# A change to a kernel

A Trainium2 kernel in raw Bass. Each change is traced through the code before it is run; then its result is given, and at the end why.

## The inputs

From the reference program:

~~~python
kernel_name = 'mk_macaron_d2_jaxref_r8_e40b61'
~~~

The reference program's inputs, by name, type and shape:

~~~text
L0_attn_x: float32 [4, 1024, 128]
L0_attn_wq: float32 [128, 16, 64]
L0_attn_bq: float32 [16, 64]
L0_attn_wk: float32 [128, 16, 64]
L0_attn_bk: float32 [16, 64]
L0_attn_wv: float32 [128, 16, 64]
L0_attn_bv: float32 [16, 64]
L0_attn_wo: float32 [16, 64, 128]
L0_attn_bo: float32 [128]
L0_ffn_Wq: float32 [128, 128]
L0_ffn_Wk_c: float32 [128, 32]
L0_ffn_Wv_c: float32 [128, 32]
L0_ffn_Wk: float32 [32, 128]
L0_ffn_Wv: float32 [32, 128]
L0_ffn_Wo: float32 [128, 128]
L0_ffn_W_shared_in: float32 [128, 512]
L0_ffn_W_shared_out: float32 [256, 128]
L0_ffn_W1_shared: float32 [128, 512]
L0_ffn_W2_experts: float32 [8, 256, 128]
L0_ffn_Wg_gate: float32 [128, 2]
L0_ffn_We_gate: float32 [128, 8]
L0_ffn_group_bias: float32 [2]
L0_ffn_expert_bias: float32 [8]
L0_ffn_norm1_w: float32 [128]
L0_ffn_norm2_w: float32 [128]
L1_attn_W_qkv: float32 [128, 3072]
L1_attn_b_qkv: float32 [3072]
L1_attn_W_out: float32 [1024, 128]
L1_attn_b_out: float32 [128]
L1_ffn_gate_w: float32 [14, 128]
L1_ffn_w1: float32 [14, 128, 256]
L1_ffn_b1: float32 [14, 256]
L1_ffn_w2: float32 [14, 256, 128]
L1_ffn_b2: float32 [14, 128]
~~~

## The kernel

This version passes the check below. Parts that the changes do not touch are left out, as marked.

~~~python
from contextlib import ExitStack
from itertools import count
import numpy as np
import concourse.bass as bass
from concourse import mybir
F32 = mybir.dt.float32
BF16 = mybir.dt.bfloat16
ALU = mybir.AluOpType
ACT = mybir.ActivationFunctionType
AX = mybir.AxisListType
P = 128
BATCH, SEQ, D = 4, 1024, 128
TOKENS = BATCH * SEQ
BT = 512
# ... lines 15 to 19 left out
GH = 4
NG = H0 // GH
# ... lines 22 to 25 left out
VW = 32
KT = SEQ // P
HID, E0, EPG = 256, 8, 4
GA = 2
H1, HD = 16, 64
NP = H1 // 2
# ... lines 32 to 34 left out
class Chain:
    def __init__(self, engine, sem, start=0):
        self.engine, self.sem, self.start, self.n = engine, sem, start, 0
    def tick(self, ins):
        ins.then_inc(self.sem, 1)
# ... lines 40 to 47 left out
def build(nc, a, out, upto=99):
    with ExitStack() as ctx:
        X = ctx.enter_context(nc.sbuf_tensor("X", [P, NT + TPB, D], F32))
# ... lines 51 to 53 left out
        PS = ctx.enter_context(nc.psum_tensor("PS", [P, 8, BT], F32))
# ... lines 55 to 75 left out
STAGES = count()
def stage(nc, ctx):
    number = next(STAGES)
# ... lines 79 to 81 left out
    def sem(name):
        if not sems:
            ctx.callback(clear)
        sems.append(nc.alloc_semaphore(f"{name}_{number}"))
# ... lines 86 to 90 left out
def start(nc, a, g):
    X, IDN, PW = g["X"], g["IDN"], g["PW"]
# ... lines 93 to 105 left out
def finish(nc, g, out):
    X = g["X"]
# ... lines 108 to 115 left out
def layernorm(nc, g):
    X, XN, XNT, IDN, PS, PW = (g[k] for k in ("X", "XN", "XNT", "IDN", "PS", "PW"))
    with ExitStack() as ctx:
# ... lines 119 to 128 left out
        with nc.Block() as block:
# ... lines 130 to 150 left out
            def _(pool):
                with pool.Fori(0, NBLK // 2) as it:
                    for u in range(2):
                        n = 2 * it + u
                        pool.wait_ge(s_mv, TPB * n + TPB)
                        pool.tensor_tensor(ve[:, u, :], mv[:, u, :, 1], eps[:, :], ALU.add).then_inc(s_ve, 1)
# ... lines 157 to 179 left out
def rope_project(nc, a, g):
    XNT, IDN, PS = g["XNT"], g["IDN"], g["PS"]
    DC = a["L0_ffn_Wk_c"].shape[1]
    with ExitStack() as ctx:
# ... lines 184 to 193 left out
        qk = sb("rp_qk", [P, 2, BT])
# ... lines 195 to 200 left out
        with nc.Block() as block:
# ... lines 202 to 248 left out
            def _(dve):
# ... lines 250 to 259 left out
                with dve.Fori(0, BATCH) as b:
                    for u in range(2):
# ... lines 262 to 269 left out
                        dve.tensor_tensor(qk[:, :, :], t1[:, :, :], t2[:, :, :], ALU.add).then_inc(s_qk, 1)
# ... lines 271 to 277 left out
            def _(act):
                with act.Fori(0, BATCH) as b:
                    for u in range(2):
# ... lines 281 to 289 left out
                        act.activation(parts[:, u, 0, :, :], qk[:, :, :], ACT.Copy).then_inc(s_h, 1)
                        act.wait_ge(s_qk, 2 * n + 2)
                        act.activation(parts[:, u, 1, :, :], res[:, :, :], ACT.Copy).then_inc(s_h, 1)
def rope_attention(nc, a, g):
    IDN, PS, QK, V, O = (g[k] for k in ("IDN", "PS", "QK", "V", "O"))
    ITERS = BATCH * NG
    STEPS = HALVES * KT
    PH = GH // 2
    TILES = PH * KT * HALVES
    LOADS = PH * (PARTS + 1)
    LATE = 3
    REST = [(1, c) for c in range(TILES // 2, TILES)]
    FIRST = [(0, c) for c in range(TILES)]
    BEGIN = [(1, c) for c in range(TILES // 2)]
    PRO = FIRST + BEGIN[:LATE] + [("turn", 0)] + BEGIN[LATE:]
    RING = REST + FIRST[:LATE] + [("turn", 1)] + FIRST[LATE:] + BEGIN[:LATE] + [("turn", 0)] + BEGIN[LATE:]
    assert len(RING) % 3 == 0
    with ExitStack() as ctx:
        sb, sem = stage(nc, ctx)
        Q = sb("ra_q", [P, 2, GH, SEQ], BF16)
        K = sb("ra_k", [P, 2, GH, SEQ], BF16)
# ... lines 311 to 320 left out
        s_mr = [[sem(f"ra_max_rows{p}_{u}") for u in range(2)] for p in range(2)]
# ... lines 322 to 333 left out
        with nc.Block() as block:
            @block.sync
            def _(sp):
# ... lines 337 to 347 left out
                def max_rows(ready, pair, u):
                    sp.wait_ge(s_mp, ready)
                    for i in range(PARTS):
                        sp.dma_start(Q[KMAX + i:KMAX + i + 1, u, PH * pair:PH * (pair + 1), :].rearrange(
                            "o j (t p) -> o (j t) p", p=P), mp[:, pair, u, i, :]).then_inc(s_mr[pair][u], 16)
# ... lines 353 to 369 left out
                sp.wait_ge(s_mr[0][0], 16 * PARTS * (ITERS // 2 + 1))
            @block.gpsimd
            def _(pool):
                def store(n, h, pairs=(0, 1)):
                    pool.wait_ge(s_of, 2 * n + h + 1)
                    for pair in pairs:
                        rows, half = slice(VW * PH * pair, VW * PH * (pair + 1)), (pair + h + 1) % 2
                        pool.dma_start(O[n + (1 if pair < h else 0), rows, half * BT:(half + 1) * BT],
                                       ot[rows, h, :]).then_inc(s_os[h], 16)
# ... lines 379 to 383 left out
                pool.wait_ge(s_os[0], 32 * (ITERS + 1))
                pool.wait_ge(s_os[1], 32 * ITERS + 16)
            @block.tensor
            def _(pe):
                def ring(number, place, use, n2, u):
                    if not isinstance(number, int) or number >= 3:
                        pe.wait_ge(s_max, number - 2)
                    if use[0] == "turn":
                        pe.wait_ge(s_mx, n2)
                        pe.transpose(PS[0:PH * KT, 5 + place % 3, 0:P], m[:, use[1], :], IDN[:, :]).then_inc(s_tile, 1)
                    else:
                        pair, c = use
                        j, t, h = PH * pair + c // (KT * HALVES), c // HALVES % KT, c % HALVES
                        pe.matmul(PS[:, 5 + place % 3, :], Q[0:KMAX, u, j, t * P:(t + 1) * P],
                                  K[0:KMAX, u, j, h * BT:(h + 1) * BT], start=True, stop=True).then_inc(s_tile, 1)
# ... lines 399 to 421 left out
                with pe.Fori(0, ITERS // 2) as it:
                    for u in range(2):
                        n = 2 * it + u
                        done = 0
                        for s in range(STEPS):
                            for pair in range(2):
                                if s == KT * pair:
                                    pe.wait_ge(s_mr[pair][u], 16 * PARTS * (it + 1))
                                scores(n, s, pair, u)
                                upto = len(RING) * (2 * s + pair + 1) // (2 * STEPS)
                                while done < upto:
                                    use = RING[done]
                                    if use in (FIRST[0], BEGIN[0]):
                                        pe.wait_ge(s_qk[use[0]][1 - u], 16 * LOADS * (it + 1 + u))
                                    ring(len(PRO) + len(RING) * n + done, len(PRO) + done, use,
# ... lines 437 to 443 left out
                for s in range(KT):
                    scores(ITERS, s, 1, 0)
                    if s == 1:
                        pe.wait_ge(s_of, 2 * ITERS + 1)
                    weigh((s - 1) % STEPS, 0 if s else 1, (1,) if s else (0, 1))
                pe.wait_ge(s_exp[1], STEPS * ITERS + KT)
                weigh(KT - 1, 0, (1,))
            @block.scalar
            def _(act):
# ... lines 453 to 462 left out
                def output(n, h, rows=slice(0, P)):
                    act.wait_ge(s_pv, STEPS * n + KT * h + 2)
                    act.wait_ge(s_os[h], 32 * n)
                    act.activation(ot[rows, h, :], PS[rows, 4, :], ACT.Copy).then_inc(s_of, 1)
                act.wait_ge(s_set, SETS)
                values(0, 16)
                with act.Fori(0, ITERS // 2) as it:
                    for u in range(2):
                        n = 2 * it + u
                        for s in range(STEPS):
# ... lines 473 to 476 left out
                            if s == KT + 4:
                                values(1 - u, 16 * (it + 1 + u))
                for s in range(KT):
                    exps(ITERS, s, 1)
                    if s == 0:
                        output(ITERS, 0)
                output(ITERS, 1, slice(VW * PH, P))
            @block.vector
            def _(dve):
                dve.memset(Q[64:128, :, :, :], 0.0).then_inc(s_set, 1)
                dve.memset(K[64:96, :, :, :], 0.0).then_inc(s_set, 1)
                dve.memset(K[96:128, :, :, :], 1.0).then_inc(s_set, 1)
                dve.memset(Q[0:64, 1, PH:GH, :], 0.0).then_inc(s_set, 1)
                dve.memset(K[0:64, 1, PH:GH, :], 0.0).then_inc(s_set, 1)
# ... lines 491 to 495 left out
                def read(number, place, use, passes, u, rows):
                    bank = 5 + place % 3
                    dve.wait_ge(s_tile, number + 1)
                    if use[0] == "turn":
                        pair = use[1]
                        dve.tensor_scalar(nm[:, :], PS[0:PH * KT, bank, 0:P], -1.0, None, ALU.mult).then_inc(s_max, 1)
                        dve.wait_ge(s_max, number + 1)
                        dve.wait_ge(s_mr[pair][u], rows)
                        ch = Chain(dve, s_ch, 3 * passes)
                        ch.link(dve.tensor_copy(mp[:, pair, u, 0, :], nm[:, :]))
                        ch.link(dve.tensor_tensor(nr[:, :], nm[:, :], mp[:, pair, u, 0, :], ALU.subtract))
                        ch.link(dve.tensor_copy(mp[:, pair, u, 1, :], nr[:, :]))
                        dve.tensor_tensor(mp[:, pair, u, 2, :], nr[:, :], mp[:, pair, u, 1, :],
                                          ALU.subtract).then_inc(s_mp, 1)
                    else:
                        pair, c = use
                        dve.tensor_reduce(mh[:, pair, c // HALVES, c % HALVES:c % HALVES + 1], PS[:, bank, :],
                                          AX.X, ALU.max).then_inc(s_max, 1)
                        if c == TILES - 1:
                            dve.wait_ge(s_max, number + 1)
                            dve.tensor_reduce(m[:, pair, :], mh[:, pair, :, :], AX.X, ALU.max).then_inc(s_mx, 1)
                for i, use in enumerate(PRO):
                    read(i, i, use, 0, 0, 0)
                with dve.Fori(0, ITERS // 2) as it:
                    for u in range(2):
                        n = 2 * it + u
                        for i, use in enumerate(RING):
                            second = use == ("turn", 1)
                            read(len(PRO) + len(RING) * n + i, len(PRO) + i, use, 2 * n + (1 if second else 2),
                                 u if second else 1 - u, 16 * PARTS * (it if second else it + u))
def broadcast_rows(ap, parts, n):
    return bass.AP(ap.tensor, ap.offset, [[0, parts], [1, n]])
def top2(dve, ch, p, w, lower, t1, t2, rank, n, e):
# ... lines 529 to 533 left out
    ch.link(dve.tensor_tensor(t2, t2, bc(lower, [[0, n], [e, e], [1, e]]), ALU.mult))
    ch.link(dve.tensor_tensor(t1, t1, t2, ALU.add))
    ch.link(dve.tensor_reduce(rank, t1, AX.X, ALU.add))
# ... lines 537 to 545 left out
def attention_output(nc, a, g, LG):
    XN, XNT, IDN, PS, PW, O = (g[k] for k in ("XN", "XNT", "IDN", "PS", "PW", "O"))
    G = GA + E0
    with ExitStack() as ctx:
# ... lines 550 to 570 left out
        with nc.Block() as block:
# ... lines 572 to 615 left out
            def _(dve):
                dve.wait_ge(s_w, 96)
                heads = PS[:, 0:TPB, :].rearrange("p j (h c) -> p (j h) c", c=VW)
                with dve.Fori(0, BATCH) as b:
                    for u in range(2):
# ... lines 621 to 627 left out
                        dve.tensor_tensor(y[:, :, :], PS[:, 5, :].rearrange("p (j c) -> p j c", j=TPB),
                                          XN[:, bass.ds(TPB * n, TPB), :], ALU.add).then_inc(s_y, 1)
                        dve.wait_ge(s_ss, TPB * (n + 1))
                        dve.tensor_scalar(ms[:, :], ss[:, :], 1.0 / D, RMS_EPS, ALU.mult, ALU.add).then_inc(s_ms, 1)
# ... lines 632 to 636 left out
                        dve.tensor_tensor(LG[:, bass.ds(TPB * n, TPB), :],
                                          PS[:, 7, 0:TPB * G].rearrange("p (j c) -> p j c", j=TPB),
                                          bc(gb[:, :], [[0, TPB], [1, G]]), ALU.add).then_inc(s_lg, 1)
# ... lines 640 to 658 left out
def route0(nc, a, LG, W):
    with ExitStack() as ctx:
# ... lines 661 to 676 left out
        with nc.Block() as block:
# ... lines 678 to 687 left out
            def _(dve):
# ... lines 689 to 697 left out
                ch.tick(dve.tensor_reduce(gs[:, :], ge[:, :, :], AX.X, ALU.add))
                ch.tick(dve.tensor_reduce(es[:, :], ee[:, :, :], AX.X, ALU.add))
                ch.link(dve.tensor_tensor(mg[:, :, 1], ge[:, :, 1], ge[:, :, 0], ALU.is_gt))
                ch.tick(dve.tensor_scalar(mg[:, :, 0], mg[:, :, 1], -1.0, 1.0, ALU.mult, ALU.add))
# ... lines 702 to 709 left out
def experts0(nc, a, g, W):
    X, XN, XNT, PS, PW = (g[k] for k in ("X", "XN", "XNT", "PS", "PW"))
# ... lines 712 to 714 left out
    with ExitStack() as ctx:
# ... lines 716 to 729 left out
        s_w, s_up, s_sg, s_h, s_dn, s_sh, s_ac, s_y, s_ss, s_ms, s_r, s_z, s_n2 = (
            sem("e0_" + n) for n in ("weights", "up_done", "silu_done", "hidden", "down_done", "shared_done", "combined",
                                     "y_ready", "squares", "mean", "rms", "z_ready", "norm_halved"))
        with nc.Block() as block:
# ... lines 734 to 785 left out
            def _(dve):
# ... lines 787 to 789 left out
                with dve.Fori(0, NBLK) as n:
# ... lines 791 to 795 left out
                    for j in range(TPB):
                        for x in range(E0):
# ... lines 798 to 801 left out
                            dve.scalar_tensor_tensor(
                                acc[:, j, :], PS[:, x // EB, x % EB * D:(x % EB + 1) * D], W[:, TPB * n + j, x:x + 1],
                                acc[:, j, :] if x else XN[:, TPB * n + j, :], ALU.mult, ALU.add).then_inc(s_ac, 1)
                    dve.wait_ge(s_ac, E0 * TPB * (n + 1))
                    dve.wait_ge(s_sh, n + 1)
                    dve.tensor_tensor(y[:, :, :], PS[:, 2, :].rearrange("p (j c) -> p j c", j=TPB), acc[:, :, :],
                                      ALU.add).then_inc(s_y, 1)
                    dve.wait_ge(s_ss, TPB * (n + 1))
                    dve.tensor_scalar(ms[:, :], ss[:, :], 1.0 / D, RMS_EPS, ALU.mult, ALU.add).then_inc(s_ms, 1)
                    dve.wait_ge(s_r, n + 1)
                    for j in range(TPB):
                        dve.scalar_tensor_tensor(z[:, j, :], y[:, j, :], r[:, j:j + 1], n2[:, :],
                                                 ALU.mult, ALU.mult).then_inc(s_z, 1)
                    dve.wait_ge(s_z, TPB * (n + 1))
                    dve.tensor_tensor(X[:, bass.ds(TPB * n, TPB), :], X[:, bass.ds(TPB * n, TPB), :], z[:, :, :],
                                      ALU.add)
def linear_attention(nc, a, g):
    X, XNT, IDN, PS = (g[k] for k in ("X", "XNT", "IDN", "PS"))
    C = H1 * HD
    CB = C // BT
    PB = BT // P
    with ExitStack() as ctx:
# ... lines 824 to 831 left out
        rows = sb("la_rows", [P, NP // PB, VW])
# ... lines 833 to 848 left out
        (s_w, s_one, s_x, s_pj, s_rd, s_ex, s_re, s_km, s_kv, s_ks, s_kst, s_ksm, s_gm, s_g, s_q, s_eq, s_qm, s_dn, s_de,
         s_z, s_zb, s_zq, s_o, s_oT, s_t, s_add) = (sem("la_" + n) for n in (
             "weights", "ones", "x_ready", "projected", "psum_read", "exp_k", "relu_k", "k_ready", "kv_done", "kv_masked",
             "sums_turned", "sums_masked", "g_done", "g_copied", "q_done", "exp_relu_q", "q_ready", "denominators",
             "eps_added", "z_ready", "z_spread", "q_scaled", "output", "output_copied", "output_turned", "added"))
        with nc.Block() as block:
            @block.sync
            def _(sp):
# ... lines 857 to 866 left out
                sp.dma_start(rows[:, :, :], a["c_rows"]).then_inc(s_w, 16)
# ... lines 868 to 870 left out
            def _(pe):
                pe.wait_ge(s_w, 11 * 16)
                pe.wait_ge(s_one, 1)
                with pe.Fori(0, BATCH) as b:
                    pe.wait_ge(s_x, b + 1)
                    def project(t):
                        pe.wait_ge(s_rd, 2 * (KT * b + t))
                        for k, w in enumerate((wk, wv)):
# ... lines 879 to 907 left out
                    for c in range(HALVES):
# ... lines 909 to 919 left out
                        pe.wait_ge(s_z, n + 1)
# ... lines 921 to 935 left out
            def _(act):
                act.wait_ge(s_w, 11 * 16)
                with act.Fori(0, BATCH) as b:
# ... lines 939 to 949 left out
                    for c in range(HALVES):
                        n = HALVES * b + c
                        for p in range(NP):
# ... lines 953 to 955 left out
                            act.activation(eq[:, p % 2, :], PS[:, p % 2, :], ACT.Exp, bias=bq[:, p:p + 1]).then_inc(s_eq, 1)
                            act.activation(rq[:, p % 2, :], PS[:, p % 2, :], ACT.Relu, bias=bq[:, p:p + 1]).then_inc(s_eq, 1)
                        act.wait_ge(s_o, n + 1)
                        act.activation(oT[:, :], PS[:, 7, :], ACT.Identity, bias=bo[:, 0:1]).then_inc(s_oT, 1)
            @block.vector
            def _(dve):
                dve.memset(ones[:, :], 1.0).then_inc(s_one, 1)
                dve.wait_ge(s_w, 11 * 16)
                with dve.Fori(0, BATCH) as b:
                    for t in range(KT + 1):
                        i = KT * b + t
                        if t < KT:
                            dve.wait_ge(s_pj, 2 * i + 1)
                            dve.tensor_tensor(tk[:, t % 2, :].rearrange("p (k c) -> p k c", k=CB), PS[:, 0:CB, :],
                                              bkv[:, 0, :].rearrange("p (k c) -> p k c", k=CB), ALU.add).then_inc(s_rd, 1)
                            dve.wait_ge(s_pj, 2 * i + 2)
                            dve.wait_ge(s_kv, i - 1) if t >= 2 else dve.wait_ge(s_kv, KT * b)
                            dve.tensor_tensor(vt[:, t % 2, :].rearrange("p (k c) -> p k c", k=CB), PS[:, CB:2 * CB, :],
                                              bkv[:, 1, :].rearrange("p (k c) -> p k c", k=CB), ALU.add).then_inc(s_rd, 1)
                        if t:
                            dve.wait_ge(s_rd, 2 * i)
                            dve.wait_ge(s_re, i)
                            dve.scalar_tensor_tensor(km[:, (t - 1) % 2, :], ek[:, (t - 1) % 2, :], 1.0,
                                                     km[:, (t - 1) % 2, :], ALU.min, ALU.add).then_inc(s_km, 1)
# ... lines 980 to 984 left out
                    dve.tensor_tensor(ksm[:, :, :].rearrange("p (k q) c -> p k q c", q=PB),
                                      PS[:, 0, 0:NP * VW].rearrange("p (k q c) -> p k q c", q=PB, c=VW),
                                      bc(rows[:, :, :], [[VW, NP // PB], [0, PB], [1, VW]]), ALU.mult).then_inc(s_ksm, 1)
                    for c in range(HALVES):
                        n = HALVES * b + c
                        for p in range(NP):
# ... lines 991 to 993 left out
                            dve.scalar_tensor_tensor(qm[:, p, :], eq[:, p % 2, :], 1.0, rq[:, p % 2, :],
                                                     ALU.min, ALU.add).then_inc(s_qm, 1)
                        dve.wait_ge(s_dn, n + 1)
                        dve.tensor_scalar(de[:, :], PS[:, 4, :], LIN_EPS, None, ALU.add).then_inc(s_de, 1)
                        dve.wait_ge(s_de, n + 1)
                        dve.reciprocal(z[:, :], de[:, :]).then_inc(s_z, 1)
# ... lines 1000 to 1003 left out
                        dve.tensor_tensor(X[:, bass.ds(TPB * n, TPB), :], X[:, bass.ds(TPB * n, TPB), :],
                                          PS[:, 3, :].rearrange("p (j c) -> p j c", j=TPB), ALU.add).then_inc(s_add, 1)
# ... lines 1006 to 1013 left out
def gates1(nc, a, g, LG):
    XNT, IDN, PS = (g[k] for k in ("XNT", "IDN", "PS"))
    with ExitStack() as ctx:
# ... lines 1017 to 1020 left out
        s_w, s_t, s_g, s_x, s_l, s_r = (sem("g1_" + n) for n in ("weights", "turned", "gates", "x_ready", "logits", "read"))
        with nc.Block() as block:
# ... lines 1023 to 1027 left out
            def _(pe):
# ... lines 1029 to 1031 left out
                with pe.Fori(0, NBLK // 2) as it:
                    for u in range(2):
                        n = 2 * it + u
# ... lines 1035 to 1041 left out
            def _(act):
                act.wait_ge(s_t, 1)
                act.activation(gT[:, :], PS[:, 7, 0:E1], ACT.Copy).then_inc(s_g, 1)
                with act.Fori(0, NBLK // 2) as it:
                    for u in range(2):
                        n = 2 * it + u
# ... lines 1048 to 1050 left out
            def _(dve):
                dve.drain().then_inc(s_r, 1)
                with dve.Fori(0, NBLK // 2) as it:
                    for u in range(2):
                        n = 2 * it + u
# ... lines 1056 to 1058 left out
def route1(nc, a, LG, W):
    with ExitStack() as ctx:
# ... lines 1061 to 1070 left out
        with nc.Block() as block:
# ... lines 1072 to 1080 left out
            def _(dve):
# ... lines 1082 to 1086 left out
                ch.link(dve.tensor_reduce(gs[:, :], p[:, :, :], AX.X, ALU.add))
# ... lines 1088 to 1091 left out
                ch.link(dve.tensor_reduce(gs[:, :], W[:, :, :], AX.X, ALU.add))
# ... lines 1093 to 1095 left out
def experts1(nc, a, g, W):
    X, XN, XNT, PS = (g[k] for k in ("X", "XN", "XNT", "PS"))
    FT = F1 // P
    with ExitStack() as ctx:
# ... lines 1100 to 1109 left out
        with nc.Block() as block:
# ... lines 1111 to 1149 left out
            def _(act):
                act.wait_ge(s_w, 80)
                with act.Fori(0, NBLK) as n:
                    for e in range(E1):
                        i = E1 * n + e
                        act.wait_ge(s_dn, i - 1 if e >= 2 else E1 * n)
                        for f in range(FT):
                            act.wait_ge(s_up, FT * i + f + 1)
                            act.activation(hh[:, e % 2, f, :], PS[:, FT * (e % 2) + f, :], ACT.Gelu,
                                           bias=b1[:, e, f:f + 1]).then_inc(s_h, 1)
            @block.vector
            def _(dve):
                dve.wait_ge(s_w, 80)
                with dve.Fori(0, NBLK) as n:
                    for e in range(E1):
                        for k in range(2):
                            if k:
                                dve.wait_ge(s_dn, E1 * n + e + 1)
                            for j in range(TPB):
                                if e or k:
                                    dve.wait_ge(s_ac, adds * n + TPB * (2 * e + k - 1) + j + 1)
                                dve.scalar_tensor_tensor(
                                    acc[:, j, :], PS[:, 4 + e % 2, j * P:(j + 1) * P] if k else b2[:, e, :],
                                    W[:, TPB * n + j, e:e + 1], acc[:, j, :] if e or k else XN[:, TPB * n + j, :],
                                    ALU.mult, ALU.add).then_inc(s_ac, 1)
# ... lines 1175 to 1178 left out
                    dve.scalar_tensor_tensor(xb, acc[:, :, :], 0.5, xb, ALU.mult, ALU.add).then_inc(s_x, 1)
# ... lines 1180 to 1186 left out
def causal_attention(nc, a, g, YT):
    XNT, IDN, PS = (g[k] for k in ("XNT", "IDN", "PS"))
    ITERS = BATCH * NP
    C = H1 * HD
    STEPS = [(qc, kt) for qc in range(HALVES) for kt in range(TPB * (qc + 1))]
    NS = len(STEPS)
    TILES = [(h, t, c) for h in range(2) for t in range(KT) for c in range(t // TPB + 1)]
    VTILES = [range(0, 3), range(3, 6), range(6, KT)]
    PREP = ([("q", 0), ("q", 1), ("k", 0), ("k", 1)] + [("v", i) for i in range(len(VTILES))]
            + [("t", i) for i in range(len(TILES))] + [("m", 0)])
    OUT = {2: ("z", 1), 4: ("y", 1), TPB + 2: ("z", 0), TPB + 4: ("y", 0)}
    CHUNKS = 4
    ADDS = [sum(kt > 0 for _, kt in STEPS[:s]) for s in range(NS + 1)]
# ... lines 1200 to 1212 stand in the diff
        sb, sem = stage(nc, ctx)
        w = sb("ca_w", [P, 2, 3, P])
        bqk = sb("ca_bqk", [P, 2, 2])
        bv = sb("ca_bv", [P, 2, P])
        wo = sb("ca_wo", [P, 2, D])
        tri = sb("ca_tri", [P, 3, P])
        trb = sb("ca_trb", [P, 3, P], BF16)
        ones = sb("ca_ones", [P, HD])
        xs = sb("ca_xs", [P, 2, SEQ])
        Q = sb("ca_q", [P, 2, 2, SEQ])
        K = sb("ca_k", [P, 2, 2, SEQ])
        qb = sb("ca_qb", [P, 2, SEQ], BF16)
        kb = sb("ca_kb", [P, SEQ], BF16)
        VA = sb("ca_v", [P, 2, KT, P])
        PR = sb("ca_p", [P, 3, 2, BT])
        S = sb("ca_s", [P, 2, 2, BT])
        ot = sb("ca_ot", [P, BT])
        su = sb("ca_su", [P, BT])
        z = sb("ca_z", [P, BT])
        on = sb("ca_on", [P, BT])
        mh = sb("ca_mh", [P, 2 * KT, HALVES])
        m = sb("ca_m", [P, 2 * KT])
        nm = sb("ca_nm", [2 * KT, P])
        s_wl = [sem(f"ca_w_loaded{u}") for u in range(2)]
# ... lines 1237 to 1247 stand in the diff
        def behind(n, qc):
# ... lines 1249 to 1254 stand in the diff
                sp.dma_start(tri[:, :, :], a["c_masks"]).then_inc(s_c, 16)
                wout = a["L1_attn_W_out"].rearrange("(p c) f -> p c f", p=NP)
                wqkv = a["L1_attn_W_qkv"].rearrange("f (t p c) -> p f t c", t=3, p=NP)
                bias = a["L1_attn_b_qkv"].rearrange("(t p c) -> p c t", t=3, p=NP)
                def load(n, u):
                    sp.dma_start(w[:, u, :, :], wqkv[n]).then_inc(s_wl[u], 16)
                    sp.dma_start(bqk[:, u, :], bias[n, :, 0:2], allow_slow_non_contiguous=True).then_inc(s_wl[u], 16)
                    row = bias[n, :, 2:3]
                    sp.dma_start(bv[:, u, :], bass.AP(row.tensor, row.offset, [[0, P], [1, P]])).then_inc(s_wl[u], 16)
                def max_rows(reads, u):
                    sp.wait_ge(s_rd, reads)
                    for h in range(2):
                        sp.dma_start(Q[HD * (1 - h):HD * (1 - h) + 1, u, h, :].rearrange("o (t p) -> o t p", p=P),
                                     nm[KT * h:KT * (h + 1), :]).then_inc(s_mr[u], 16)
                load(0, 0)
                load(1, 1)
                max_rows(PRO, 0)
                with sp.Fori(0, ITERS // 2) as it:
                    for u in range(2):
                        n = 2 * it + u
                        sp.wait_ge(s_rd, PRO + USES * n)
                        load((n + 2) % NP, u)
                        sp.dma_start(wo[:, u, :], wout[n % NP]).then_inc(s_wo[u], 16)
                        max_rows(number(n, ("m", 0)) + 1, 1 - u)
                for u in range(2):
                    sp.wait_ge(s_wl[u], 48 * (ITERS // 2 + 1))
# ... lines 1281 to 1291 stand in the diff
                    elif kind == "v":
                        for j, t in enumerate(VTILES[i]):
                            mm = pe.matmul(PS[:, bank, j * P:(j + 1) * P], xs[:, u, t * P:(t + 1) * P], w[:, u, 2, :],
                                           start=True, stop=True)
                    elif kind == "t":
                        if i == 0:
                            pe.wait_ge(s_rd, rd_k)
                        h, t, c = TILES[i]
                        width = min(BT, (t + 1) * P - c * BT)
                        diagonal = c == t // TPB
                        mm = pe.matmul(PS[:, bank, 0:width], qb[:, h, t * P:(t + 1) * P], kb[:, c * BT:c * BT + width],
                                       start=True, stop=not diagonal)
                        if diagonal:
                            mm = pe.matmul(PS[:, bank, width - P:width], trb[:, 0, :], trb[:, 1, :], start=False, stop=True)
                    elif kind == "m":
                        mm = pe.transpose(PS[0:2 * KT, bank, 0:P], m[:, :], IDN[:, :])
                    elif kind == "z":
                        for h in range(2):
                            mm = pe.matmul(PS[HD * h:HD * (h + 1), bank, :], ones[:, :], S[:, i, h, :], start=True,
                                           stop=True, skip_group_check=True)
                    else:
                        mm = pe.matmul(PS[:, bank, :], wo[:, u, :], on[:, :], start=True, stop=True)
                    mm.then_inc(s_ring, 1)
# ... lines 1315 to 1317 left out
                def scores(n, s, u):
                    qc, kt = STEPS[s]
                    off, diagonal = span(s), kt >= qc * TPB
                    pe.wait_ge(s_exp, NS * n + s)
                    for h in range(2):
                        bank = 2 * (s % 2) + h
                        mm = pe.matmul(PS[:, bank, off:BT], K[:, u, h, kt * P:(kt + 1) * P],
                                       Q[:, u, h, qc * BT + off:(qc + 1) * BT], start=True, stop=not diagonal)
                        if diagonal:
                            mm = pe.matmul(PS[:, bank, off:off + P], trb[:, 0, :], trb[:, 2, :], start=False, stop=True)
                    mm.then_inc(s_st, 1)
                def weigh(n, s, u):
                    qc, kt = STEPS[s]
                    off, last = span(s), s + 1 == NS or STEPS[s + 1][0] != qc
                    if kt == 0:
                        pe.wait_ge(s_ot, HALVES * n + qc)
                    pe.wait_ge(s_exp, NS * n + s + 2)
                    for h in range(2):
                        mm = pe.matmul(PS[HD * h:HD * (h + 1), 4, off:BT], VA[:, u, kt, HD * h:HD * (h + 1)],
                                       PR[:, s % 3, h, off:BT], start=(kt == 0), stop=last, skip_group_check=True)
                    mm.then_inc(s_pv, 1)
                pe.wait_ge(s_c, 16)
                pe.wait_ge(s_set, SETS)
                pe.wait_ge(s_wl[0], 48)
                pe.wait_ge(s_x, 1)
# ... lines 1343 to 1355 stand in the diff
                                    weigh(n, s - 1, u)
                                if use is None:
                                    continue
                                kind, half = use
                                if use == ("q", 0):
                                    pe.wait_ge(s_wl[1 - u], 48 * (it + 1 + u))
                                    pe.wait_ge(s_x, n + 2)
                                elif kind == "m":
                                    pe.wait_ge(s_mx, n + 2)
                                elif kind == "z":
                                    pe.wait_ge(s_sum, added(n, half))
                                elif kind == "y":
                                    pe.wait_ge(s_on, behind(n, half) + 1)
                                    pe.wait_ge(s_wo[(u - half) % 2], 16 * (it + 1 - (half if u == 0 else 0)))
# ... lines 1370 to 1381 stand in the diff
                act.wait_ge(s_c, 16)
                for n1 in range(2):
                    act.activation(xs[:, n1, :], XNT[:, 0:SEQ], ACT.Copy).then_inc(s_x, 1)
                def output(n, qc, steps):
# ... lines 1386 to 1392 stand in the diff
                        for s in range(NS):
                            qc, kt = STEPS[s]
                            off = max(0, kt * P - qc * BT)
                            act.wait_ge(s_st, NS * n + s + 1)
                            act.wait_ge(s_pv, NS * n + s)
                            act.wait_ge(s_sum, ADDS[NS] * n + (ADDS[s - 2] + 2 if s >= 2 else 2 - (2 - s)))
                            act.activation(PR[:, s % 3, :, off:BT], PS[:, 2 * (s % 2):2 * (s % 2) + 2, off:BT],
                                           ACT.Exp, scale=float(HD) ** -0.5).then_inc(s_exp, 1)
                            if kt == 0:
# ... lines 1402 to 1407 stand in the diff
                                act.wait_ge(s_ring, PRO + USES * n)
                                act.activation(xs[:, u, :], XNT[:, bass.ds(SEQ * ((n + 2) % ITERS // NP), SEQ)],
                                               ACT.Copy).then_inc(s_x, 1)
                        output(n, 1, NS)
            @block.gpsimd
            def _(pool):
                pool.wait_ge(s_set, SETS)
                pool.drain().then_inc(s_sum, 2)
                with pool.Fori(0, ITERS) as n:
                    for s, (qc, kt) in enumerate(STEPS):
                        off = max(0, kt * P - qc * BT)
                        if kt == 0:
                            continue
                        pool.wait_ge(s_exp, NS * n + s + 2)
                        if kt == 1:
                            pool.wait_ge(s_first, HALVES * n + qc + 1)
                        else:
                            pool.wait_ge(s_sum, ADDS[NS] * n + ADDS[s] + 2)
                        pool.tensor_tensor(S[:, qc, :, off:BT], S[:, qc, :, off:BT], PR[:, s % 3, :, off:BT],
# ... lines 1427 to 1435 stand in the diff
                    dve.memset(K[upper, u, 0, :], 1.0).then_inc(s_set, 1)
                    dve.memset(K[lower, u, 1, :], 1.0).then_inc(s_set, 1)
                dve.memset(qb[upper, 0, :], 0.0).then_inc(s_set, 1)
                dve.memset(qb[lower, 1, :], 0.0).then_inc(s_set, 1)
                dve.memset(ones[:, :], 1.0).then_inc(s_set, 1)
                dve.memset(S[:, 1, :, :], 1.0).then_inc(s_set, 1)
                dve.memset(mh[:, :, :], -3e38)
                dve.memset(ot[:, :], 0.0)
                dve.memset(wo[:, 1, :], 0.0)
                dve.memset(YT[:, :, :], 0.0).then_inc(s_set, 1)
                dve.wait_ge(s_c, 16)
                dve.tensor_copy(trb[:, :, :], tri[:, :, :]).then_inc(s_set, 1)
                dve.wait_ge(s_set, SETS)
                dve.drain().then_inc(s_pv, 2)
                def read(num, place, use, u, n, rows=None):
                    kind, i = use
                    bank = 5 + place % 3
# ... lines 1453 to 1461 stand in the diff
                        if kind == "k":
                            ins = dve.tensor_scalar(kb[:, i * BT:(i + 1) * BT], PS[:, bank, :], bqk[:, u, t:t + 1],
                                                    None, ALU.add)
                    elif kind == "v":
                        t = VTILES[i]
                        ins = dve.tensor_tensor(VA[:, u, t[0]:t[-1] + 1, :],
                                                PS[:, bank, 0:len(t) * P].rearrange("p (j c) -> p j c", j=len(t)),
                                                bc(bv[:, u, :], [[0, len(t)], [1, P]]), ALU.add)
                    elif kind == "t":
                        h, t, c = TILES[i]
                        width = min(BT, (t + 1) * P - c * BT)
                        ins = dve.tensor_reduce(mh[:, h * KT + t, c:c + 1], PS[:, bank, 0:width], AX.X, ALU.max)
                    elif kind == "m":
                        dve.wait_ge(*rows)
                        ins = dve.tensor_scalar(nm[:, :], PS[0:2 * KT, bank, 0:P], -1.0, None, ALU.mult)
                    elif kind == "z":
                        ins = dve.tensor_copy(su[:, :], PS[:, bank, :])
                    else:
                        dve.wait_ge(s_rd, num)
                        y = YT[:, (n + NP - 1) // NP if i else n // NP + 1, i * BT:(i + 1) * BT]
                        ins = dve.tensor_tensor(y, y, PS[:, bank, :], ALU.add)
                    ins.then_inc(s_rd, 1)
                def invert(num, past, chunk):
                    if chunk < CHUNKS:
                        cols = slice(chunk * BT // CHUNKS, (chunk + 1) * BT // CHUNKS)
                        dve.wait_ge(s_rd, num + 1)
                        dve.reciprocal(z[:, cols], su[:, cols]).then_inc(s_z, 1)
                    else:
                        dve.wait_ge(s_z, CHUNKS * (past + 1))
                        dve.wait_ge(s_ot, past)
                        dve.tensor_tensor(on[:, :], ot[:, :], z[:, :], ALU.mult).then_inc(s_on, 1)
                def maxima(num):
                    dve.wait_ge(s_rd, num)
                    dve.tensor_reduce(m[:, :], mh[:, :, :], AX.X, ALU.max).then_inc(s_mx, 1)
                dve.wait_ge(s_wl[0], 48)
                for i, use in enumerate(PREP):
                    if use[0] == "m":
                        maxima(i)
                    read(i, i, use, 0, 0, (s_set, SETS))
                with dve.Fori(0, ITERS // 2) as it:
                    for u in range(2):
                        n = 2 * it + u
                        for s in range(NS):
                            for use in RING[s]:
                                if use == ("q", 0):
                                    dve.wait_ge(s_wl[1 - u], 48 * (it + 1 + u))
                                if use[0] == "m":
                                    maxima(number(n, use))
                                read(number(n, use), PRO + PLACE[use], use, 1 - u, n, (s_mr[u], 32 * (it + 1)))
                                for chunk in range(CHUNKS + 1):
                                    z_use = AT.get(PLACE[use] - 1 - chunk)
                                    if z_use and z_use[0] == "z":
                                        invert(number(n, z_use), behind(n, z_use[1]), chunk)
                read(PRO + USES * ITERS, PRO, ("z", 1), 1, ITERS)
                for chunk in range(CHUNKS + 1):
                    invert(PRO + USES * ITERS, behind(ITERS, 1), chunk)
                read(PRO + USES * ITERS + 1, PRO + 1, ("y", 1), 1, ITERS)
def causal_output(nc, a, g, YT):
    X, IDN, PS = (g[k] for k in ("X", "IDN", "PS"))
    with ExitStack() as ctx:
        sb, sem = stage(nc, ctx)
        bo = sb("co_bo", [P, 1])
        yb = sb("co_yb", [P, 2, BT])
        s_c, s_y, s_t, s_a = (sem("co_" + n) for n in ("bias", "y_biased", "y_turned", "added"))
        with nc.Block() as block:
# ... lines 1527 to 1532 left out
            def _(act):
                act.wait_ge(s_c, 16)
                with act.Fori(0, BATCH) as b:
                    for u in range(2):
                        act.wait_ge(s_t, 2 * b)
                        act.activation(yb[:, u, :], YT[:, b + 1, u * BT:(u + 1) * BT], ACT.Identity,
                                       bias=bo[:, 0:1]).then_inc(s_y, 1)
# ... lines 1540 to 1550 left out
            def _(dve):
                with dve.Fori(0, BATCH) as b:
                    for u in range(2):
# ... lines 1554 to 1556 left out
                        dve.tensor_tensor(xb, xb, PS[:, u, :].rearrange("p (j c) -> p j c", j=TPB),
                                          ALU.add).then_inc(s_a, 1)
def constants():
# ... lines 1560 to 1564 left out
    rows = np.zeros((P, NP // pb, VW), np.float32)
    for h in range(2):
        for p in range(NP):
            spread[32 * (p % pb) + 2 * (p // pb) + h, p, h * HD:(h + 1) * HD] = 1.0
        for k in range(NP // pb):
            rows[h * HD:(h + 1) * HD, k, 2 * k + h] = 1.0
    return {
# ... lines 1572 to 1575 left out
        "c_rows": rows,
        "c_blocks": np.kron(np.eye(2, dtype=np.float32), np.ones((HD, HD), np.float32)),
# ... lines 1578 to 1587 left out
def kernel(**inputs):
# ... lines 1589 to 1592 left out
    for name, value in [(n, inputs[n]) for n in _INS] + list(constants().items()):
        array = np.ascontiguousarray(value)
        arrays[f"in_{name}"] = array
        args[name] = nc.dram_tensor(f"in_{name}", array.shape, mybir.dt.from_np(array.dtype), kind="ExternalInput").ap()
    out = nc.dram_tensor("out_0_dram", [BATCH, SEQ, D], F32, kind="ExternalOutput").ap()
# ... lines 1598 to 1600 left out
~~~

## The check

Each version is built for the chip and then run in the instruction-level simulator with its race detector on. The run must end, and the outputs must be finite and agree with the reference within bounds. A version can fail by a data race, a semaphore race, a deadlock, NaN or inf, wrong values, a read of memory that it has not written, or a refusal by the build. The simulator fills memory that was never written with NaN and refuses most reads of bytes that still belong to an earlier tile. The race detector takes semaphore waits and drains, with what follows from them, as order. Queue order serves between TensorE's matmuls and transposes, except in the row-tile case below; on another engine it does not order a compute instruction's write after an earlier compute instruction's read, whatever the distance. It also counts as data races, when nothing orders them, two engines on one PSUM bank and 32-partition quadrant, reads included; two matmuls from different row tiles of one tiling mode into one bank and quadrant; and two Pool instructions in which different Q7 cores both read or both write the same 16 partitions, the cores being counted from each operand's start partition. A wait on an engine's compute instruction covers its earlier compute instructions. Most reads of SBUF or PSUM bytes last written under another tensor's name are refused, padding included.

## Change 1, to the kernel above

~~~diff
--- before.py
+++ after.py
@@ -1200,13 +1200,14 @@
     LEAD = 2
     RING, at = [], 0
     for s in range(NS):
-        upto = min(len(PREP) * (s + 1) // (NS - LEAD), len(PREP))
-        RING.append(([OUT[s]] if s in OUT else []) + PREP[at:upto])
+        upto = min((len(PREP) - 1) * (s + 1) // (NS - LEAD), len(PREP) - 1)
+        RING.append(([OUT[s]] if s in OUT else []) + (PREP[-1:] if s == NS - LEAD else []) + PREP[at:upto])
         at = upto
     USES = sum(map(len, RING))
     PRO = len(PREP)
     PLACE = {use: i for i, use in enumerate(x for uses in RING for x in uses)}
     AT = {i: use for use, i in PLACE.items()}
+    QKS = PREP[:4]
     assert USES % 3 == 0
     assert all(PLACE["y", i] - PLACE["z", i] > CHUNKS + 1 for i in range(2))
     with ExitStack() as ctx:
@@ -1237,11 +1238,11 @@
         s_mr = [sem(f"ca_max_rows{u}") for u in range(2)]
         s_wo = [sem(f"ca_wo_loaded{u}") for u in range(2)]
         (s_c, s_set, s_x, s_ring, s_rd, s_mx, s_st, s_exp, s_pv, s_ot,
-         s_first, s_sum, s_z, s_on) = (
+         s_full, s_first, s_sum, s_z, s_on) = (
             sem("ca_" + n) for n in (
                 "constants", "set", "x_ready", "ring_filled", "ring_read", "m_ready", "scores_ready",
                 "exp_done", "pv_done", "o_copied",
-                "first_exps", "exps_added", "z_ready", "o_divided"))
+                "qk_copied", "first_exps", "exps_added", "z_ready", "o_divided"))
         SETS = 14
         def number(n, use):
             return PRO + USES * n + PLACE[use]
@@ -1249,6 +1250,7 @@
             return HALVES * n if qc else HALVES * n + 1
         def added(n, qc):
             return ADDS[NS] * n + (0 if qc else ADDS[TPB]) + 2
+        lower, upper = slice(0, HD), slice(HD, P)
         with nc.Block() as block:
             @block.sync
             def _(sp):
@@ -1281,11 +1283,13 @@
                     sp.wait_ge(s_mr[u], 32 * (ITERS // 2 + 1 - u))
             @block.tensor
             def _(pe):
-                def turn(num, place, use, u, rd_k):
+                def turn(num, place, use, u, rd_k, qks, before):
                     kind, i = use
                     bank = 5 + place % 3
                     if not isinstance(num, int) or num >= 3:
                         pe.wait_ge(s_rd, num - 2)
+                    if before in QKS:
+                        pe.wait_ge(s_full, qks + QKS.index(before) + 1)
                     if kind in "qk":
                         mm = pe.matmul(PS[:, bank, :], w[:, u, "qk".index(kind), :], xs[:, u, i * BT:(i + 1) * BT],
                                        start=True, stop=True)
@@ -1343,13 +1347,14 @@
                 for i, use in enumerate(PREP):
                     if use[0] == "m":
                         pe.wait_ge(s_mx, 1)
-                    turn(i, i, use, 0, PREP.index(("k", 1)) + 1)
+                    turn(i, i, use, 0, PREP.index(("k", 1)) + 1, 0, PREP[i - 3] if i >= 3 else None)
                 with pe.Fori(0, ITERS // 2) as it:
                     for u in range(2):
                         n = 2 * it + u
                         for s in range(NS):
                             if s == 0:
                                 pe.wait_ge(s_mr[u], 32 * (it + 1))
+                                pe.wait_ge(s_full, len(QKS) * (n + 1))
                             scores(n, s, u)
                             for i, use in enumerate(RING[s] + [None]):
                                 if s and i == len(RING[s]) // 2:
@@ -1370,12 +1375,13 @@
                                 of_last = kind in "zy" and half == 1
                                 buffers = u if kind in "zy" and half == 0 else 1 - u
                                 assert of_last or kind not in "zy" or buffers == u
-                                turn(number(n, use), PRO + PLACE[use], use, buffers, number(n, ("k", 1)) + 1)
+                                turn(number(n, use), PRO + PLACE[use], use, buffers, number(n, ("k", 1)) + 1,
+                                     len(QKS) * (n + 1), AT.get(PLACE[use] - 3))
                         weigh(n, NS - 1, u)
                 pe.wait_ge(s_sum, added(ITERS, 1))
-                turn(PRO + USES * ITERS, PRO, ("z", 1), 1, 0)
+                turn(PRO + USES * ITERS, PRO, ("z", 1), 1, 0, 0, None)
                 pe.wait_ge(s_on, behind(ITERS, 1) + 1)
-                turn(PRO + USES * ITERS + 1, PRO + 1, ("y", 1), 1, 0)
+                turn(PRO + USES * ITERS + 1, PRO + 1, ("y", 1), 1, 0, 0, None)
             @block.scalar
             def _(act):
                 act.drain().then_inc(s_exp, 1)
@@ -1386,7 +1392,17 @@
                     act.wait_ge(s_pv, NS * n + steps + 2)
                     act.wait_ge(s_on, HALVES * n + qc + 1)
                     act.activation(ot[:, :], PS[:, 4, :], ACT.Copy).then_inc(s_ot, 1)
+                def read(num, place, use, u):
+                    kind, i = use
+                    t = "qk".index(kind)
+                    act.wait_ge(s_ring, num + 1)
+                    for h, rows in enumerate((lower, upper)):
+                        ins = act.activation((Q, K)[t][rows, u, h, i * BT:(i + 1) * BT], PS[rows, 5 + place % 3, :],
+                                             ACT.Identity, bias=bqk[rows, u, t:t + 1])
+                    ins.then_inc(s_full, 1)
                 act.wait_ge(s_set, SETS)
+                for i, use in enumerate(QKS):
+                    read(i, i, use, 0)
                 with act.Fori(0, ITERS // 2) as it:
                     for u in range(2):
                         n = 2 * it + u
@@ -1402,6 +1418,9 @@
                                 act.wait_ge(s_ring, number(n, ("z", qc)) + 1 - (0 if qc else USES))
                                 act.wait_ge(s_exp, NS * n + s + 2)
                                 act.activation(S[:, qc, :, :], PR[:, s % 3, :, :], ACT.Copy).then_inc(s_first, 1)
+                            for use in RING[s]:
+                                if use in QKS:
+                                    read(number(n, use), PRO + PLACE[use], use, 1 - u)
                             if s == TPB:
                                 output(n, 0, TPB)
                             if s == NS - 2:
@@ -1427,9 +1446,6 @@
                                            ALU.add).then_inc(s_sum, 1)
             @block.vector
             def _(dve):
-                def half(q, u, h, i, rows):
-                    return q[rows, u, h, i * BT:(i + 1) * BT]
-                lower, upper = slice(0, HD), slice(HD, P)
                 for u in range(2):
                     dve.memset(Q[upper, u, 0, :], 0.0).then_inc(s_set, 1)
                     dve.memset(Q[lower, u, 1, :], 0.0).then_inc(s_set, 1)
@@ -1453,9 +1469,7 @@
                     dve.wait_ge(s_ring, num + 1)
                     if kind in "qk":
                         t = "qk".index(kind)
-                        full = (Q, K)[t]
                         for h, r in enumerate((lower, upper)):
-                            dve.tensor_scalar(half(full, u, h, i, r), PS[r, bank, :], bqk[r, u, t:t + 1], None, ALU.add)
                             if kind == "q":
                                 ins = dve.tensor_scalar(qb[r, h, i * BT:(i + 1) * BT], PS[r, bank, :], bqk[r, u, t:t + 1],
                                                         None, ALU.add)
~~~

### Trace

1. Hunks in order, all in `causal_attention`.
- H1: `RING` spreads `PREP[:-1]` over steps and puts `("m", 0)` at step `NS - LEAD`; adds `QKS = PREP[:4]`. Touches `PLACE`, `USES` and ring banks 5 to 7.
- H2: new semaphore `s_full`.
- H3: `lower`, `upper` move to the outer scope.
- H4: `turn` gains `qks`, `before` and a wait on `s_full`.
- H5: the prologue call passes `PREP[i - 3]`; `s_full >= 4(n+1)` before `scores` at s = 0.
- H6: the loop call passes `AT.get(PLACE[use] - 3)`; the epilogue passes `None`.
- H7: new ScalarE `read`: PSUM bank `5 + place % 3` to `Q`/`K` with bias `bqk`, increments `s_full`; four prologue calls.
- H8: ScalarE `read` in the loop for `use in QKS`, buffer `1 - u`.
- H9: `half` and the slices leave the DVE block.
- H10: the DVE write of `Q`/`K` is removed; the writes of `qb`, `kb` stay.

2. Constants. The lines for `HALVES` and `TPB` are left out; the shapes `SEQ/BT` and `BT/P` give 2 and 4. KT = 8, NS = 4 + 8 = 12, ITERS = 32. `TILES` holds 4·1 + 4·2 = 12 per head, 24 in all. `len(PREP)` = 4 + 3 + 24 + 1 = 32 = PRO. `USES` = 31 + 1 + 4 = 36, and 36 % 3 = 0.

3. H1, the new ring. `upto` = 31(s+1)//10 gives 3, 6, 9, 12, 15, 18, 21, 24, 27, 31, 31, 31.
- s0: q0, q1, k0 at places 0 to 2. s1: k1, v0, v1 at 3 to 5.
- s2: z1 at 6, then 7 to 9. s3: 10 to 12. s4: y1 at 13, then 14 to 16. s5: 17 to 19.
- s6: z0 at 20, then 21 to 23. s7: 24 to 26. s8: y0 at 27, then 28 to 30. s9: 31 to 34. s10: m at 35. s11: empty.
y minus z is 7 > 5, so both asserts hold. The inverts at places 7 to 11 and 21 to 25 all exist. `("m", 0)` still follows every `t` tile and is still last, so `number(n, m) + 1` = PRO + USES(n+1). The reorder is consistent.

4. H2, H3, H9, H10: names. Fifteen names match fifteen strings. In DVE `read`, `ins` is still set for `q` inside the loop and for `k` after it. No wait leaves with the removed lines. The ScalarE operands are fp32 PSUM in, fp32 SBUF out and a pointer bias on the same rows, all legal for that engine.

5. H7, who reads the ring bank in the prologue? For i = 0 the bank is 5. PE runs `mm = pe.matmul(PS[:, bank, :], w[...], xs[...])` with `mm.then_inc(s_ring, 1)`, so `s_ring` = 1.
- DVE: `dve.wait_ge(s_ring, num + 1)`, then `dve.tensor_scalar(qb[r, h, ...], PS[r, bank, :], ...)` for `lower` and `upper`.
- ScalarE: `act.wait_ge(s_ring, num + 1)`, then `act.activation(..., PS[rows, 5 + place % 3, :], ...)` for `lower` and `upper`.
Both read bank 5, partitions 0 to 63 and then 64 to 127, released by the same value 1.

6. Does any wait order these two readers? Before its read ScalarE waits on `s_c`, `s_set >= 14` and `s_ring >= 1`. The `s_set` increments come from DVE instructions that precede DVE's read. `s_ring >= 1` follows PE's waits `s_c`, `s_set`, `s_wl[0]`, `s_x`, and no `s_rd` wait, because `num` = 0 is below 3. So ScalarE has seen nothing of DVE's read. DVE waits on `s_c`, `s_set`, `s_wl[0]`, `s_ring` and never on `s_full`. The kernel and the diff between them print both `read` bodies in full, so no unseen line decides this. The Trainium skill, page "PSUM — Partial Sum Buffer", states that a ScalarE read and a VectorE read of one bank and quadrant at once raise the collision error and mostly return wrong data. The check counts two engines on one bank and quadrant as a data race, reads included. All four quadrants of bank 5 are shared without order: a data race at the first ring use.

7. The same pair repeats. Prologue i = 1, 2, 3 use banks 6, 7, 5. For i = 3 PE has waited `s_rd >= 1`, which covers DVE's read of use 0 only, so use 3 is again unordered. For `k` DVE reads `PS[:, bank, :]` whole for `kb`. In the loop, n = 0, q0 has num 32 and bank 5 + 32 % 3 = 7; both engines wait `s_ring >= 33`. The middle trip n = 15 has num 572 and the last, n = 31, has 1148, with the same pair each time.

8. Is `bqk` loaded before ScalarE reads it? PE waits `s_wl[0] >= 48` before turn 0, and `pe.wait_ge(s_wl[1 - u], 48 * (it + 1 + u))` before q0 in the loop; ScalarE inherits both through `s_ring`. The reload: SP waits `s_rd >= PRO + USES * n`, then `load((n + 2) % NP, u)` overwrites `bqk[:, u]`. At n = 0, `s_rd >= 32` implies PE's turn 31, which follows turn 6 with its wait `s_full >= 4`. ScalarE's four reads of buffer 0 are thus done. Closed by the H4 wait.

9. H4 to H6, `s_full` counts. Prologue: i = 3, 4, 5, 6 have `before` q0, q1, k0, k1 and wait 1, 2, 3, 4, each on the bank being reused. Loop n = 0: places 3 to 6 wait 4 + 1 to 4 + 4 = 8; ScalarE's loop reads bring 5 to 8. At n = 31 they wait 129 to 132, and the total is 4 + 4·32 = 132. Places 0 to 2 give `AT.get` of a negative index, `None`; the prior users are places 33 to 35, DVE-only. The s = 0 wait 4(n+1) covers the reads made in trip n − 1. The counts agree.

10. n = 0: PE issues scores(0), then q0, q1, k0, whose ring banks need only `s_rd` from DVE. ScalarE does exp(0), the `S` copy, then three reads needing `s_ring` 33 to 35. PE's scores(1) needs `s_exp >= 1`; turn k1 needs `s_full >= 5`, which ScalarE reaches in step 0. v0 needs 6 and v1 needs 7, also from step 0. ScalarE step 1 reads k1 after exp(1); exp(1) needs `s_pv >= 1` from DVE's drain. z1 at step 2 needs 8. No cycle forms.

11. Write after read on `Q`, `K` buffer `1 - u`. ScalarE's write follows `s_ring`, raised by a PE matmul later than the scores of trip n − 1, and a wait on that instruction covers the earlier ones. The `max_rows` DMA writes row 64 for h = 0 and row 0 for h = 1, while ScalarE writes `lower` for h = 0 and `upper` for h = 1, so these are disjoint, as are the memset halves.

12. Weighing. One fault stands: ScalarE and VectorE read the same ring bank and quadrants after the same `s_ring` value with no order between them. It holds on every schedule and is met first at prologue use q0, bank 5. The asserts, counts, buffer reuse and progress all closed. The forecast is a data race by PSUM bank conflict.

Verdict before the run: it fails with a data race (chance of passing: 3 in 100).

### Result

The version failed with a data race.

~~~text
PsumBankConflict: PSUM bank conflict (core 0): Activation READ(PS) and the earlier DVE READ(PS) both use PSUM bank 5, partitions 0-31, and nothing orders them: the earlier instruction is DVE instruction #5274 and engine Activation is only synchronized with DVE instructions through #5273.
Prior Instruction I-13151 : DVE TensorScalarPtr wait:S[ca_ring_filled_24]>=1 out=[dt.bfloat16@ca_qb_24_set:[[2048, 64], [1, 512]]] in=[dt.float32@PS_set+2560:[[4096, 64], [1, 512]], dt.float32@ca_bqk_24_set:[[4, 64], [1, 1]]] op0=AluOpType.add reverse0=False op1=AluOpType.bypass reverse1=False apply_transpose=False is_tensor_scalar_addr=False is_scalar_tensor_tensor=False is_tensor_tensor_scan=False negate_second_output=False 
Current Instruction I-12706 : ACT Activation wait:S[ca_ring_filled_24]>=1 out=[dt.float32@ca_q_24_set:[[4096, 64], [1, 512]]] in=[dt.float32@PS_set+2560:[[4096, 64], [1, 512]], dt.float32@ca_bqk_24_set:[[4, 64], [1, 1]], 1, 0] func=ActivationFunctionType.Identity 
~~~

## Trying a fix

Steps 5 and 6 found this: the Activation read I-12706 and DVE read I-13151 are prologue use q0, both released by `ring_filled` 1 on bank 5. ScalarE knows DVE only through #5273, one short of #5274. Its `read` needs a wait on DVE's completed use, which serves prologue and loop.

~~~diff
--- before.py
+++ after.py
@@ -1396,5 +1396,5 @@
                     kind, i = use
                     t = "qk".index(kind)
-                    act.wait_ge(s_ring, num + 1)
+                    act.wait_ge(s_rd, num + 1)
                     for h, rows in enumerate((lower, upper)):
                         ins = act.activation((Q, K)[t][rows, u, h, i * BT:(i + 1) * BT], PS[rows, 5 + place % 3, :],
~~~

`s_rd` reaches `num + 1` on DVE's last instruction for that use, after its own `s_ring` wait, so the fill and both DVE reads precede ScalarE. The `s_full` wait in `turn` still delays the refill. The new risk is a cycle: DVE's first three uses of a trip need nothing from ScalarE's same step, and k1 needs only step 0's `s_full`, so none appears. A hidden race elsewhere in the new ring remains the doubt. Chance of passing: 88 in 100.

The patched version passed the check.

The pass confirms the order that `act.wait_ge(s_rd, num + 1)` supplies, and that no cycle or second fault stops the simulated run; the patched version was not run on a chip. The patch cures the fault in prologue and loop, since both call this `read`, and keeps the move to ScalarE. It puts ScalarE's whole read of a `q` or `k` use after DVE's; the rule itself asks for order only within one bank and quadrant.

## Why change 1 failed

Two engines may not use one PSUM bank and 32-partition quadrant without order between them, reads included. The check and the Trainium skill, page "PSUM — Partial Sum Buffer", agree on this. A chip would be harmed whenever the two reads overlap (not run). Before the change DVE alone read the bank for `q` and `k` uses, in its own queue, so the wait on the fill was enough.

The trace in hindsight. Steps 5 and 6 decided it, and both hold. Step 2 took `HALVES` = 2 and `TPB` = 4 from shapes, because their lines are left out, and the ring places and counts of steps 3 and 7 to 10 rest on those values. The failing run stopped at the first ring use, so it tested neither the repeats of step 7 nor the closures of steps 8 to 11. The patched version ran through to the end and passed, which agrees with those closures. Its ScalarE `read` waits on `s_rd`, and through DVE's own wait on `s_ring` it keeps the order after PE that steps 8 and 11 use. The trace named no second fault and none appeared.

To carry over. When part of a PSUM evacuation moves to a second engine, list every remaining reader of that bank and quadrant. A shared wait on the producer does not order the readers. Readers on different engines need an order between them, by a wait of one on the other, direct or through a third engine. Reading the other's SBUF copy instead avoids the shared bank, but needs a wait on that copy.
